# A change to a kernel

A Trainium2 kernel in raw Bass. Each change is traced through the code before it is run; then its result is given, and at the end why.

## The inputs

From the reference program:

~~~python
kernel_name = 'mk_gnn_ffn_d2_gnn_r8_c8ee6a'
~~~

The reference program's inputs, by name, type and shape:

~~~text
x: float32 [6250, 512]
src: int32 [100000]
dst: int32 [100000]
edge_attr_20: float32 [100000, 20]
edge_attr_3: float32 [100000, 3]
edge_weight: float32 [100000]
L0_gnn_W_in2f_s: float32 [128, 128]
L0_gnn_W_in2f_v: float32 [128, 128]
L0_gnn_Wf1: float32 [20, 128]
L0_gnn_bf1: float32 [128]
L0_gnn_Wf2: float32 [128, 768]
L0_gnn_bf2: float32 [768]
L0_gnn_W1_s: float32 [256, 128]
L0_gnn_W1_v: float32 [256, 128]
L0_gnn_W2_s: float32 [128, 128]
L0_gnn_W2_v: float32 [128, 128]
L0_ffn_w_up: float32 [256, 512]
L0_ffn_w_down: float32 [512, 256]
L1_gnn_weight: float32 [512, 512]
L1_gnn_bias: float32 [512]
L1_ffn_router_w: float32 [512, 8]
L1_ffn_router_b: float32 [8]
L1_ffn_W1: float32 [8, 512, 256]
L1_ffn_b1: float32 [8, 256]
L1_ffn_W2: float32 [8, 256, 512]
L1_ffn_b2: float32 [8, 512]
~~~

## The kernel

This version passes the check below. Parts that the changes do not touch are left out, as marked.

~~~python
from contextlib import ExitStack
import numpy as np
import concourse.bass as bass
from concourse import mybir
from concourse.bass import ds
ALU = mybir.AluOpType
ACT = mybir.ActivationFunctionType
AX = mybir.AxisListType
F32 = mybir.dt.float32
F32R = mybir.dt.float32r
BF16 = mybir.dt.bfloat16
I32 = mybir.dt.int32
U32 = mybir.dt.uint32
P = 128
D = 512
N_NODES = 6250
N_EDGES = 100000
N_RBF = 20
FF = 256
N_EXP = 8
NB = -(-N_NODES // P)
# ... lines 22 to 37 stand in the diff
Y0 = float(1.0 / np.sqrt(4.0 * np.pi))
Y1_SCALE = float(np.sqrt(3.0 / (4.0 * np.pi)))
ROUND = 12582912.0
class Link:
    def __init__(self, eng, sem):
        self.eng, self.sem, self.base, self.n = eng, sem, 0, 0
    def __call__(self, ins):
        self.n += 1
        ins.then_inc(self.sem, 1)
        self.eng.wait_ge(self.sem, self.base + self.n)
    def enter(self, i, per):
        self.start, self.per = self.base + self.n, per
        self.base, self.n = self.start + i * per, 0
    def leave(self, count):
        assert self.n == self.per, (self.n, self.per)
        self.base, self.n = self.start + count * self.per, 0
ONE = 4
ONE_DMA = 16
class Space:
# ... lines 57 to 59 left out
    def sb(self, name, shape, dt=F32):
        return self.ctx.enter_context(self.nc.sbuf_tensor(f"{self.tag}_{name}", shape, dt))
    def psum(self, name, shape, dt=F32):
        return self.ctx.enter_context(self.nc.psum_tensor(f"{self.tag}_{name}", shape, dt))
    def sem(self, name):
        return self.ctx.enter_context(self.nc.semaphore(f"{self.tag}_{name}"))
# ... lines 66 to 71 left out
    def prime(self, sp, io, start_word=None):
        for sem in self.sems:
            sp.sem_inc(sem, ONE)
        for k, sem in enumerate(self.dma_sems):
            sp.dma_start(start_word[:, 2 * k:2 * k + 2], io["consts"][:, 0:2]).then_inc(sem, ONE_DMA)
def sort_and_embed(nc, io, shared):
    with ExitStack() as ctx:
        m = Space(nc, ctx, "p1")
        const = m.sb("const", [P, C_END])
        bkt_f = m.sb("bkt_f", [P, NG + 1])
        ident = const[:, C_ID:C_ID + P]
        rec = m.sb("rec", [P, COLS, REC])
        src = m.sb("src", [P, COLS], I32)
        dst = m.sb("dst", [P, COLS], I32)
        work_i = m.sb("work_i", [P, COLS], I32)
        bucket = m.sb("bucket", [P, COLS])
# ... lines 88 to 94 stand in the diff
        total_i = m.sb("total_i", [P, 64], I32)
# ... lines 96 to 104 stand in the diff
        row = m.sb("row", [P, 2, D])
        stats = m.sb("stats", [P, 8])
        mv = m.sb("mv", [P, 4])
        w_s = m.sb("w_s", [P, P])
        w_v = m.sb("w_v", [P, P])
        eps = m.sb("eps", [P, 1])
        ones = m.sb("ones", [P, P])
        zeros = m.sb("zeros", [P, 2 * D])
# ... lines 113 to 119 left out
        ready = m.sem("ready")
        squares = m.sem("squares")
        lengths = m.sem("lengths")
        counted = m.sem("counted")
        summed = m.sem("summed")
        placed = m.sem("placed")
# ... lines 126 to 132 stand in the diff
        stats_ok = m.sem("stats_ok")
        var_ok = m.sem("var_ok")
        std_ok = m.sem("std_ok")
        xn_ok = m.sem("xn_ok")
        turned = m.sem("turned")
        xT_ok = m.sem("xT_ok")
        embedded = m.sem("embedded")
# ... lines 140 to 145 stand in the diff
        def _(sp):
            m.prime(sp, io, start_word)
            sp.dma_start(const[:], io["consts"]).then_inc(loaded, 16)
            sp.dma_start(src[:], io["src"]).then_inc(loaded, 16)
            sp.dma_start(dst[:], io["dst"]).then_inc(loaded, 16)
            sp.dma_start(rec[:], io["edges"]).then_inc(rec_loaded, 16)
# ... lines 152 to 205 stand in the diff
        def _(pe):
            pe.wait_ge(counted, 1)
            nc.tensor.matmul(ps_c[:, 0, 0:64], const[:, C_TRI:C_TRI + P], count[:], start=True, stop=True)
            nc.tensor.matmul(ps_c[:, 1, 0:64], ones[:], count[:], start=True, stop=True).then_inc(summed, 1)
            pe.wait_ge(scaled, 2)
            with pe.Fori(0, NB) as t:
                pe.wait_ge(xn_ok, t + 1)
                for k in range(4):
                    part = xn[:, 0:P] if k == 0 else xn[:, P + k - 1:D:3]
                    mm = nc.tensor.transpose(ps_t[:, k, :], part, ident)
                mm.then_inc(turned, 1)
                pe.wait_ge(xT_ok, t + 1)
                pe.wait_ge(row_ok, ONE + t)
                for k in range(4):
                    mm = nc.tensor.matmul(ps_o[:, k, :], xT[:, k, :], (w_s if k == 0 else w_v)[:],
                                          start=True, stop=True)
                mm.then_inc(embedded, 1)
        @block.scalar
        def _(act):
            act.wait_ge(w_loaded, 32)
            nc.scalar.mul(w_s[:], w_s[:], float(1 / np.sqrt(P))).then_inc(scaled, 1)
# ... lines 227 to 238 stand in the diff
            nc.vector.memset(eps[:], EPS).then_inc(ready, 1)
            nc.vector.memset(zeros[:], 0.0).then_inc(ready, 1)
            link(nc.vector.memset(zero[:], 0.0))
            link(nc.vector.memset(ones[:], 1.0))
            link(nc.vector.memset(pos[:], -1.0))
            link(nc.vector.memset(count[:], 0.0))
            dve.wait_ge(loaded, 48)
            link(nc.vector.tensor_scalar(work_i[:], src[:], 7, None, ALU.arith_shift_right))
            link(nc.vector.tensor_copy(bucket[:], work_i[:]))
            with dve.Fori(0, NBKT) as b:
                link.enter(b, 1)
                link(nc.vector.tensor_scalar(match[:], bucket[:], const[:, ds(C_BKT + b, 1)], 0.0,
                                             ALU.is_equal, ALU.add, accum_out=count[:, ds(b, 1)]))
                link.leave(NBKT)
            nc.vector.memset(before[:], 0.0).then_inc(counted, 1)
            dve.wait_ge(summed, 1)
            link(nc.vector.tensor_scalar(groups[:], ps_c[:, 1, 0:64], float(GE - 1), None, ALU.add))
            link(nc.vector.tensor_copy(total_i[:], groups[:]))
            link(nc.vector.tensor_scalar(total_i[:], total_i[:], 8, None, ALU.arith_shift_right))
            link(nc.vector.tensor_copy(groups[:], total_i[:]))
            link(nc.vector.memset(first[:], 0.0))
# ... lines 260 to 273 stand in the diff
            link(nc.vector.tensor_copy(rec[:, :, R_DST].bitcast(I32), dst[:]))
            link(nc.vector.tensor_tensor(place[:], rec[:, :, R_Y], rec[:, :, R_Y], ALU.mult))
            for k in (1, 2):
                link(nc.vector.tensor_tensor(match[:], rec[:, :, R_Y + k], rec[:, :, R_Y + k], ALU.mult))
                link(nc.vector.tensor_tensor(place[:], place[:], match[:], ALU.add))
            nc.vector.tensor_copy(norm[:], place[:]).then_inc(squares, 1)
            dve.wait_ge(lengths, 1)
            link(nc.vector.reciprocal(norm[:], norm[:]))
# ... lines 282 to 288 stand in the diff
            with dve.Fori(1, NB) as b:
                link.enter(b - 1, 1)
                link(nc.vector.scalar_tensor_tensor(out=bkt_f[:, 1:], in0=const[:, C_GRP:C_GRP + NG],
                                                    scalar=first[:, ds(b, 1)], in1=bkt_f[:, 1:],
                                                    op0=ALU.is_ge, op1=ALU.add))
                link.leave(NB - 1)
            link(nc.vector.tensor_copy(bkt_i[:], bkt_f[:]))
            link(nc.vector.memset(keep[:], 0.0))
            link(nc.vector.tensor_tensor(keep[:, 2:], bkt_f[:, 2:], bkt_f[:, 1:NG], ALU.is_equal))
            def node_tile(t, k, x_count, out_count):
                dve.wait_ge(x_in[k], x_count)
                nc.vector.bn_stats(stats[:, 0:6], xt[:, k, :]).then_inc(stats_ok, 1)
                dve.wait_ge(stats_ok, t + 1)
                dve.sem_inc(shared["passed"], 1)
                nc.vector.bn_aggr(mv[:, 0:2], stats[:, 0:6]).then_inc(var_ok, 1)
                dve.wait_ge(std_ok, t + 1)
                link(nc.vector.reciprocal(mv[:, 3:4], mv[:, 2:3]))
                nc.vector.tensor_scalar(xn[:], xt[:, k, :], mv[:, 0:1], mv[:, 3:4],
                                        ALU.subtract, ALU.mult).then_inc(xn_ok, 1)
                dve.wait_ge(embedded, t + 1)
                if out_count is not None:
                    dve.wait_ge(row_out[k], ONE_DMA + out_count)
                nc.vector.tensor_copy(row[:, k, :], ps_o[:].rearrange("p k f -> p (k f)")).then_inc(row_ok, 1)
            with dve.Fori(0, NB // 2) as t:
                link.enter(t, 2)
                for k in range(2):
                    node_tile(2 * t + k, k, 16 * t + 16, 16 * t)
                link.leave(NB // 2)
            node_tile(NB - 1, 0, 16 * (NB // 2 + 1), 16 * (NB // 2))
def edge_sums(nc, io, shared):
    with ExitStack() as ctx:
        m = Space(nc, ctx, "p2")
        const, bkt_i, keep = shared["const"], shared["bkt_i"], shared["keep"]
        ident = const[:, C_ID:C_ID + P]
        iota = const[:, C_IOTA:C_IOTA + P]
# ... lines 324 to 332 left out
        rec = m.sb("rec", [P, 2, 2, 2, REC])
        feat = m.sb("feat", [P, 2, 2, 2, REC])
        got = m.sb("got", [P, 2, 4, D])
# ... lines 336 to 344 left out
        sums = m.sb("sums", [P, 2, 2 * D])
# ... lines 346 to 356 left out
        passed = shared["passed"]
# ... lines 358 to 371 left out
        def load_records(sp, tile, q, k, sem):
            row = ds(q * 4 * P, 4 * P) if not isinstance(q, int) else slice(q * 4 * P, (q + 1) * 4 * P)
            sp.dma_start(tile[:, k].rearrange("p g j w -> p g (j w)"),
                         io["sorted"][row, :].rearrange("(g p j) w -> p g (j w)", g=2, j=2)).then_inc(sem[k], 16)
        @block.sync
        def _(sp):
# ... lines 378 to 381 left out
            for k in range(2):
                load_records(sp, rec, k, k, rec_in)
# ... lines 384 to 387 left out
            def put_sums(entry, k):
                at = sp.value_load(bkt_i[0:1, ds(entry, 1)], min_val=0, max_val=NB - 1)
                sp.wait_ge(sums_ok, ONE + entry + 1)
                sp.sem_inc(shared["passed"], 1)
                sp.wait_ge(sums_out, ONE_DMA + entry * 16)
                sp.sem_inc(shared["passed"], 1)
                sp.dma_start(io["agg"][ds(at * P, P), :], sums[:, k, :]).then_inc(sums_out, 16)
            with sp.Fori(0, NQ // 2) as i:
                for u in range(2):
# ... lines 397 to 400 left out
                    load_records(sp, rec, 2 * i + u + 2, u, rec_in)
                    put_sums(4 * i + 2 * u + 1, 0)
            put_sums(NG, 1)
            sp.wait_ge(sums_out, ONE_DMA + 16 * (NG + 1))
            for k in range(2):
                sp.wait_ge(rec_in[k], 16 * (NQ // 2 + 1))
                sp.wait_ge(feat_in[k], 16 * (NQ // 2 + 2))
        @block.gpsimd
        def _(pool):
            def gather(k, c):
                nc.gpsimd.indirect_dma_start(
                    out=got[:, k, c, :], out_offset=None, in_=io["table_a"],
                    in_offset=bass.IndirectOffsetOnAxis(
                        ap=rec[:, k, c // 2, c % 2, R_DST:R_DST + 1].bitcast(U32), axis=0)).then_inc(got_in[k][c], 16)
# ... lines 415 to 425 left out
            with pool.Fori(1, NQ // 2) as i:
                for k in range(2):
                    pool.wait_ge(rec_in[k], 16 * i + 16)
                    for c in range(4):
                        pool.wait_ge(msg_ok, ONE + 8 * i + 4 * k + c - 6)
                        pool.sem_inc(passed, 1)
                        gather(k, c)
                    pool.wait_ge(spent, ONE + 8 * i + 4 * k - 3)
                    pool.sem_inc(passed, 1)
                    one_hots(k)
            pool.wait_ge(msg_ok, ONE + NQ * 4 - 3)
            pool.wait_ge(rec_in[0], 16 * (NQ // 2) + 16)
            for c in range(4):
                gather(0, c)
            pool.wait_ge(spent, ONE + 4 * NQ - 3)
            one_hots(0)
        @block.tensor
        def _(pe):
            def turn(k, count):
                pe.wait_ge(feat_in[k], count)
                for c in range(4):
                    mm = nc.tensor.transpose(ps_f[0:N_RBF + 1, c * P:(c + 1) * P],
                                             feat[:, k, c // 2, c % 2, 0:N_RBF + 1], ident)
                mm.then_inc(turned, 1)
# ... lines 450 to 460 left out
            def add_up(q, c, n, group):
# ... lines 462 to 467 left out
                A, B = ps_a[:, g, 0, :], ps_a[:, g, 1, :]
# ... lines 469 to 474 left out
                for k in range(3):
                    mm = nc.tensor.matmul(B[:, (k + 1) * P:(k + 2) * P], m3[:, b, k, :], one,
                                          start=False, stop=last and k == 2, skip_group_check=True)
                mm.then_inc(spent, 1)
            pe.wait_ge(weights, 3)
            for bank in range(2):
                mm = nc.tensor.matmul(ps_a[:, 1, bank, :], blank[:, 0:P], blank[:], start=True, stop=True)
            mm.then_inc(spent, 1)
# ... lines 483 to 500 left out
        def _(act):
# ... lines 502 to 514 left out
            def products(k, chunks, n, count):
                for c in chunks:
# ... lines 517 to 520 left out
                    nc.scalar.mul(dot0[:, k, c, :], got[:, k, c, P:2 * P], word[:, R_Y:R_Y + 1]).then_inc(dot0_ok, 1)
# ... lines 522 to 527 left out
            with act.Fori(0, NQ // 2) as i:
# ... lines 529 to 535 left out
                link.leave(NQ // 2)
        @block.vector
        def _(dve):
            link = Link(dve, link_d)
# ... lines 540 to 545 left out
            link(nc.vector.tensor_scalar(bf2[:, 0:P], bf2[:, 0:P], Y0, None, ALU.mult))
            link(nc.vector.tensor_scalar(bf2[:, 2 * P:3 * P], bf2[:, 2 * P:3 * P], float(1 / np.sqrt(3)), None, ALU.mult))
            link(nc.vector.tensor_scalar(bf2[:, 3 * P:], bf2[:, 3 * P:], Y0, None, ALU.mult))
# ... lines 549 to 563 left out
            def messages(k, c, n, count):
                b = c % 2
                word = rec[:, k, c // 2, b]
                row = got[:, k, c, :]
                dve.wait_ge(spent, ONE + n - 2)
                dve.wait_ge(dot0_ok, n + 1)
                link(nc.vector.scalar_tensor_tensor(out=dot[:, b, :], in0=row[:, 2 * P:3 * P],
                                                    scalar=word[:, R_Y + 1:R_Y + 2], in1=dot0[:, k, c, :],
                                                    op0=ALU.mult, op1=ALU.add))
                link(nc.vector.scalar_tensor_tensor(out=dot[:, b, :], in0=row[:, 3 * P:4 * P],
                                                    scalar=word[:, R_Y + 2:R_Y + 3], in1=dot[:, b, :],
                                                    op0=ALU.mult, op1=ALU.add))
                dve.wait_ge(w_ok, n + 1)
                W = ps_w[:, b, :]
                nc.vector.tensor_tensor(m1[:, c, :], dot[:, b, :], W[:, 2 * P:3 * P], ALU.mult)
                nc.vector.tensor_tensor(m02[:, c], row[:, 0:P].unsqueeze(1).to_broadcast([P, 2, P]),
                                        W[:, 0:2 * P].rearrange("p (j f) -> p j f", j=2), ALU.mult)
                nc.vector.tensor_tensor(m3[:, c], row[:, P:].rearrange("p (j f) -> p j f", j=3),
                                        W[:, 3 * P:].unsqueeze(1).to_broadcast([P, 3, P]),
                                        ALU.mult).then_inc(msg_ok, 1)
            def add_group(k, entry):
                dve.wait_ge(spent, ONE + 2 * entry + 1)
                dve.wait_ge(sums_out, ONE_DMA + 16 * entry)
                dve.wait_ge(sums_ok, ONE + entry)
                nc.vector.scalar_tensor_tensor(
                    out=sums[:, k, :], in0=sums[:, 1 - k, :], scalar=keep[:, ds(entry, 1)],
                    in1=ps_a[:, k].rearrange("p b n -> p (b n)"), op0=ALU.mult, op1=ALU.add).then_inc(sums_ok, 1)
            h_part(0, 1)
            with dve.Fori(0, NQ // 2) as i:
                link.enter(i, 16)
# ... lines 594 to 602 left out
                link.leave(NQ // 2)
            add_group(1, NG)
class Norms:
    def __init__(self, nc, m, tiles, passed):
# ... lines 607 to 611 left out
        self.passed = passed
        self.var_ok = m.sem("var_ok")
        self.std_ok = m.sem("std_ok")
    def tile(self, dve, j, rows):
        dve.sem_inc(self.passed, 1)
        self.nc.vector.bn_stats(self.stats[:, j, :], rows).then_inc(self.stats_ok, 1)
    def scale(self, dve, link, stats_count, batch):
        v, r, t, out, std = (self.small[:, k, :] for k in range(5))
        dve.wait_ge(self.stats_ok, stats_count)
        dve.sem_inc(self.passed, 1)
# ... lines 622 to 628 left out
        link(self.nc.vector.tensor_tensor(t, r, r, ALU.mult))
        link(self.nc.vector.tensor_tensor(t, t, v, ALU.mult))
        link(self.nc.vector.tensor_scalar(t, t, -0.5, 1.5, ALU.mult, ALU.add))
        link(self.nc.vector.tensor_tensor(out, r, t, ALU.mult))
# ... lines 633 to 636 left out
    def apply(self, out, rows, j):
        return self.nc.vector.tensor_scalar(out, rows, self.mv[:, j, 0:1], self.small[:, 3, j:j + 1],
                                            ALU.subtract, ALU.mult)
def node_layers(nc, io, shared):
    with ExitStack() as ctx:
        m = Space(nc, ctx, "p3")
        const, acc = shared["const"], shared["acc"]
# ... lines 644 to 650 stand in the diff
        w2v = m.sb("w2v", [P, P])
        wup = m.sb("wup", [P, 4, FF])
        wdn = m.sb("wdn", [P, 2, D])
        qup = m.sb("qup", [P, 4, FF], BF16)
        qdn = m.sb("qdn", [P, 2, D], BF16)
        wg = m.sb("wg", [P, 4, D])
        bias = m.sb("bias", [P, D])
# ... lines 658 to 663 left out
        xn = m.sb("xn", [P, TB, D])
        tmp = m.sb("tmp", [P, 2, D])
        qb = m.sb("qb", [P, 2, D], BF16)
# ... lines 667 to 669 left out
        row = m.sb("row", [P, 2, D])
        scal = m.sb("scal", [P, 8, TB])
        norms = Norms(nc, m, TB, shared["passed"])
        ps_1 = m.psum("ps_1", [P, 2, 512])
        ps_2 = m.psum("ps_2", [P, 2, 512])
        ps_b = m.psum("ps_b", [P, 2, 1024], BF16)
        ps_3 = m.psum("ps_3", [P, 2, 512])
        x_in = m.sem("x_in")
# ... lines 678 to 684 stand in the diff
        totals = m.sem("totals")
        first_ok = m.primed("first_ok")
        soft_ok = m.sem("soft_ok")
        vT_ok = m.primed("vT_ok")
        sT_ok = m.primed("sT_ok")
        second_ok = m.primed("second_ok")
# ... lines 691 to 699 left out
        xn_ok = m.sem("xn_ok")
# ... lines 701 to 703 left out
        row_ok = m.primed("row_ok")
        row_out = [m.primed_dma(f"row_out{k}") for k in range(2)]
# ... lines 706 to 709 left out
        def uses(i, j):
            return (EVEN if j % 2 == 0 else ODD) * i + j // 2 + 1
        @block.sync
        def _(sp):
            m.prime(sp, io, start_word)
            weights = [(w1s, "w1s"), (w1v, "w1v"), (w2s, "w2s"), (w2v, "w2v"), (wup, "wup"), (wdn, "wdn"), (wg, "wg")]
            for tile, name in weights:
# ... lines 717 to 729 stand in the diff
        def _(pe):
            pe.wait_ge(measured, 1)
            nc.tensor.matmul(ps_1[:, 0, 0:2], onesf[:], wsum[:, 0:2], start=True, stop=True).then_inc(totals, 1)
            pe.wait_ge(scaled, 1)
            pe.wait_ge(ternary, 1)
            with pe.Fori(0, NBATCH) as i:
                t = i * TB
                def back(j):
                    pe.wait_ge(sT_ok, ONE + t + j + 1)
                    pe.wait_ge(vT_ok, ONE + t + j + 1)
                    pe.wait_ge(x1_ok, ONE + t + (j - 1 if j else 0))
                    for k in range(4):
                        mm = nc.tensor.matmul(ps_2[:, j % 2, k * P:(k + 1) * P], sT[:, j % 2, k, :],
                                              (w2s if k == 0 else w2v)[:], start=True, stop=True)
# ... lines 744 to 757 stand in the diff
                        back(j - 1)
                back(TB - 1)
                for j in range(TB):
                    b = j % 2
                    pe.wait_ge(q_ok, t + j + 1)
                    for k in range(4):
                        mm = nc.tensor.transpose(ps_b[:, b, k * P:(k + 1) * P], qb[:, b, k * P:(k + 1) * P], ident_b[:])
                    mm.then_inc(qturn_ok, 1)
                    pe.wait_ge(qT_ok, 2 * t + j + 1)
                    for k in range(4):
                        mm = nc.tensor.matmul(ps_3[:, b, 0:FF], qT[:, b, k, :], qup[:, k, :], start=(k == 0), stop=(k == 3))
                    mm.then_inc(up_ok, 1)
                for j in range(TB):
                    b = j % 2
                    pe.wait_ge(q2_ok, t + j + 1)
                    for k in range(2):
                        mm = nc.tensor.transpose(ps_b[:, b, k * P:(k + 1) * P], qb[:, b, k * P:(k + 1) * P], ident_b[:])
                    mm.then_inc(qturn_ok, 1)
                    pe.wait_ge(qT_ok, 2 * t + TB + j + 1)
                    pe.wait_ge(x2_ok, ONE + t + (j - 1 if j else 0))
                    for k in range(2):
                        mm = nc.tensor.matmul(ps_2[:, b, :], qT[:, b, k, :], qdn[:, k, :], start=(k == 0), stop=(k == 1))
                    mm.then_inc(down_ok, 1)
                for j in range(TB):
                    b = j % 2
                    pe.wait_ge(xn_ok, t + j + 1)
                    for k in range(4):
                        mm = nc.tensor.transpose(ps_3[:, b, k * P:(k + 1) * P], xn[:, j, k * P:(k + 1) * P], ident)
                    mm.then_inc(xturn_ok, 1)
                    pe.wait_ge(xT_ok, t + j + 1)
                    pe.wait_ge(row_ok, ONE + t + (j - 1 if j else 0))
                    for k in range(4):
                        mm = nc.tensor.matmul(ps_1[:, b, :], xT[:, b, k, :], wg[:, k, :], start=(k == 0), stop=(k == 3))
                    mm.then_inc(prod_ok, 1)
        @block.scalar
        def _(act):
            act.wait_ge(w_in, 16 * 8)
            nc.scalar.mul(w1s[:], w1s[:], float(1 / np.sqrt(2 * P)))
            nc.scalar.mul(w1v[:], w1v[:], float(1 / np.sqrt(2 * P)))
# ... lines 797 to 799 left out
            link = Link(act, link_a)
            with act.Fori(0, NBATCH) as i:
                t = i * TB
                link.enter(i, 2 * TB)
                for j in range(TB):
                    b = j % 2
                    act.wait_ge(first_ok, ONE + t + j + 1)
                    act.wait_ge(second_ok, ONE + t + (j - 1 if j else 0))
                    nc.scalar.copy(sT[:, b, 1:4, :], ps_1[:, b, P:].rearrange("p (k n) -> p k n", k=3)).then_inc(vT_ok, 1)
                    act.wait_ge(sT_ok, ONE + t + j)
                    link(nc.scalar.activation(soft[:], ps_1[:, b, 0:P], ACT.Abs))
# ... lines 811 to 813 left out
                for j in range(TB):
# ... lines 815 to 817 left out
                    nc.scalar.copy(qT[:, b], ps_b[:, b, 0:D].rearrange("p (k n) -> p k n", k=4)).then_inc(qT_ok, 1)
# ... lines 819 to 826 left out
                for j in range(TB):
# ... lines 828 to 832 left out
                    act.wait_ge(row_out[b], ONE_DMA + 16 * (uses(i, j) - 1))
                    nc.scalar.copy(row[:, b, :], ps_1[:, b, :]).then_inc(row_ok, 1)
                link.leave(NBATCH)
        @block.gpsimd
        def _(pool):
            pool.wait_ge(w_in, 16 * 8)
            with pool.Fori(0, NB) as t:
                pool.wait_ge(xn_ok, t + 1)
                nc.gpsimd.tensor_tensor(acc[:, ds(t, 1), :], acc[:, ds(t, 1), :], bias[:].unsqueeze(1), ALU.add)\
                  .then_inc(biased, 1)
        @block.vector
        def _(dve):
            link = Link(dve, link_d)
# ... lines 846 to 855 left out
            link(nc.vector.tensor_scalar(wsum[:, 2:4], ps_1[:, 0, 0:2], 1.0 / (D * FF), EPS, ALU.mult, ALU.max))
            link(nc.vector.reciprocal(wsum[:, 4:6], wsum[:, 2:4]))
            for k, w, q in ((0, wup, qup), (1, wdn, qdn)):
                link(nc.vector.tensor_scalar(w[:], w[:], wsum[:, 4 + k:5 + k], ROUND, ALU.mult, ALU.add))
                link(nc.vector.tensor_scalar(w[:], w[:], ROUND, 1.0, ALU.subtract, ALU.min))
                link(nc.vector.tensor_scalar(q[:], w[:], -1.0, None, ALU.max))
            nc.vector.tensor_scalar(wsum[:, 2:4], wsum[:, 2:4], 1.0 / 127.0, None, ALU.mult).then_inc(ternary, 1)
            dve.wait_ge(ternary, 1)
            dve.wait_ge(x_in, 16)
            def scales(a, k):
                link(nc.vector.tensor_scalar(scal[:, a, :], scal[:, a, :], EPS, None, ALU.max))
                link(nc.vector.reciprocal(scal[:, a + 1, :], scal[:, a, :]))
                nc.vector.tensor_scalar(scal[:, a + 1, :], scal[:, a + 1, :], 127.0, None, ALU.mult)
                link(nc.vector.tensor_scalar(scal[:, a + 2, :], scal[:, a, :], wsum[:, 2 + k:3 + k], None, ALU.mult))
            with dve.Fori(0, NBATCH) as i:
# ... lines 871 to 907 left out
                def add_ffn(j):
                    dve.wait_ge(down_ok, ONE + t + j + 1)
                    a = row_of(j)
                    nc.vector.scalar_tensor_tensor(out=a, in0=ps_2[:, j % 2, :], scalar=scal[:, 5, j:j + 1], in1=a,
                                                   op0=ALU.mult, op1=ALU.add).then_inc(x2_ok, 1)
# ... lines 913 to 924 left out
                for j in range(TB):
                    norms.apply(xn[:, j, :], row_of(j), j).then_inc(xn_ok, 1)
                link.leave(NBATCH)
            dve.wait_ge(biased, NB)
def neighbour_sums(nc, io, shared):
    with ExitStack() as ctx:
        m = Space(nc, ctx, "p4")
        const, bkt_i, acc = shared["const"], shared["bkt_i"], shared["acc"]
        passed = shared["passed"]
        iota = const[:, C_IOTA:C_IOTA + P]
        QB = 4
        STEPS = NQ // QB
        rec = m.sb("rec", [P, QB, 2, 2, REC])
# ... lines 938 to 948 left out
        def load_records(sp, q, k):
            row = ds(q * 4 * P, 4 * P) if not isinstance(q, int) else slice(q * 4 * P, (q + 1) * 4 * P)
            sp.dma_start(rec[:, k].rearrange("p g j w -> p g (j w)"),
                         io["sorted"][row, :].rearrange("(g p j) w -> p g (j w)", g=2, j=2)).then_inc(rec_in[k], 16)
# ... lines 953 to 964 left out
        def _(pool):
            def gather(k):
                for c in range(4):
                    nc.gpsimd.indirect_dma_start(
                        out=got[:, k, c, :], out_offset=None, in_=io["table_b"],
                        in_offset=bass.IndirectOffsetOnAxis(
                            ap=rec[:, k, c // 2, c % 2, R_DST:R_DST + 1].bitcast(U32), axis=0)).then_inc(got_in[k], 16)
# ... lines 972 to 974 left out
            with pool.Fori(1, STEPS) as i:
                for k in range(QB):
                    pool.wait_ge(rec_in[k], 16 * i + 16)
                    pool.wait_ge(spent, ONE + 4 * (QB * i + k - QB) + 5)
                    pool.sem_inc(passed, 1)
# ... lines 980 to 1022 left out
def route(nc, io, shared):
    with ExitStack() as ctx:
        m = Space(nc, ctx, "p5a")
        const, acc = shared["const"], shared["acc"]
        ident = const[:, C_ID:C_ID + P]
        place, weight, tile_expert = shared["place"], shared["weight"], shared["tile_expert"]
        TB, E = 7, N_EXP
        NBATCH = NB // TB
# ... lines 1031 to 1034 left out
        zero = m.sb("zero", [P, NB])
# ... lines 1036 to 1060 left out
        x_in = m.sem("x_in")
        link_d = m.sem("link_d")
        xn_ok = m.sem("xn_ok")
# ... lines 1064 to 1072 left out
        scattered = shared["moved"]
        block = ctx.enter_context(nc.Block())
        @block.sync
        def _(sp):
            m.prime(sp, io)
            sp.dma_start(tri[:], io["consts"][:, C_TRI:C_TRI + P]).then_inc(w_in, 16)
            sp.dma_start(tile_no[:], io["consts"][:, C_GRP:C_GRP + NT]).then_inc(w_in, 16)
# ... lines 1080 to 1082 left out
            sp.dma_start(shared["w1"][:], io["ew1"]).then_inc(x_in, 16)
            sp.dma_start(shared["b1"][:], io["b1"].to_broadcast([P, E * FF])).then_inc(x_in, 16)
            sp.wait_ge(x_in, 16 * 2)
        @block.gpsimd
        def _(pool):
            def scatter(j, count):
                pool.wait_ge(rows_ok, count)
                pool.sem_inc(shared["passed"], 1)
                for k in range(2):
                    nc.gpsimd.indirect_dma_start(
                        out=io["packed"], out_offset=bass.IndirectOffsetOnAxis(ap=at[:, j, k:k + 1], axis=0),
                        in_=xn[:, j, :], in_offset=None).then_inc(scattered[j], 16)
# ... lines 1095 to 1097 left out
            for j in range(TB):
                pool.wait_ge(scattered[j], 32 * NBATCH)
        @block.tensor
        def _(pe):
            pe.wait_ge(w_in, 16 * 5)
            with pe.Fori(0, NBATCH) as i:
                t = i * TB
                for j in range(TB):
                    b = j % 2
                    pe.wait_ge(xn_ok, t + j + 1)
                    pe.wait_ge(xT_ok, ONE + t + max(j - 1, 0))
                    for k in range(4):
                        mm = nc.tensor.transpose(ps_t[:, b, k * P:(k + 1) * P], xn[:, j, k * P:(k + 1) * P], ident)
                    mm.then_inc(turned, 1)
# ... lines 1112 to 1131 left out
        def _(dve):
# ... lines 1133 to 1136 left out
            with dve.Fori(0, NBATCH) as i:
# ... lines 1138 to 1146 left out
                for j in range(TB):
                    dve.wait_ge(turned, ONE + t + max(j - TB + 1, 0))
                    norms.apply(xn[:, j, :], row_of(j), j).then_inc(xn_ok, 1)
# ... lines 1150 to 1153 left out
            dve.wait_ge(kept, ONE + NBATCH)
# ... lines 1155 to 1176 left out
            rows, tiles, first, start = (count[:, k, :] for k in range(4))
# ... lines 1178 to 1204 left out
            def send(i, first_batch):
                for j in range(TB):
                    if not first_batch:
                        dve.wait_ge(scattered[j], 32 * i)
# ... lines 1209 to 1211 left out
                    nc.vector.tensor_scalar(xn[:, j, :].unsqueeze(1), acc[:, one, :], norm[:, 0, one], norm[:, 1, one],
                                            ALU.subtract, ALU.mult).then_inc(rows_ok, 1)
# ... lines 1214 to 1221 left out
def logits(pe, nc, ready, count, ps_l, xT, rw, j, done):
    pe.wait_ge(ready, count)
    for k in range(4):
        mm = nc.tensor.matmul(ps_l[:, j * N_EXP:(j + 1) * N_EXP], xT[:, j % 2, k, :], rw[:, k, :],
                              start=(k == 0), stop=(k == 3))
    mm.then_inc(done, 1)
def expert_tiles(nc, io, shared):
    with ExitStack() as ctx:
# ... lines 1230 to 1234 left out
        rows = m.sb("rows", [P, 2, D])
# ... lines 1236 to 1247 left out
        first_ok = m.primed("first_ok")
# ... lines 1249 to 1263 left out
        def _(sp):
            m.prime(sp, io, start_word)
            def load(n, k):
                sp.dma_start(rows[:, k, :], io["packed"][tile_rows(n), :]).then_inc(rows_in[k], 16)
# ... lines 1268 to 1273 left out
            sp.dma_start(b2[:], io["b2"].to_broadcast([P, N_EXP * D])).then_inc(w_in, 16)
# ... lines 1275 to 1284 left out
            for k in range(2):
                sp.wait_ge(y_out[k], ONE_DMA + 16 * N2)
        @block.tensor
        def _(pe):
            def turn(n, k, count):
                pe.wait_ge(rows_in[k], count)
                pe.wait_ge(xT_ok, ONE + n - 1)
                for c in range(4):
                    mm = nc.tensor.transpose(ps_x[:, k, c * P:(c + 1) * P], rows[:, k, c * P:(c + 1) * P], ident)
                mm.then_inc(turned, 1)
            def first_layer(n, k):
# ... lines 1296 to 1298 left out
                for c in range(4):
                    mm = nc.tensor.matmul(ps_h[:, k, 0:FF], xT[:, k, c, :],
                                          w1[:, ds(e, 1), c, :].rearrange("p o f -> p (o f)"),
                                          start=(c == 0), stop=(c == 3))
                mm.then_inc(first_ok, 1)
            def turn_hidden(n, k):
                pe.wait_ge(hid_ok, ONE + n + 1)
                pe.wait_ge(hT_ok, ONE + n - 1)
                for f in range(2):
                    mm = nc.tensor.transpose(ps_g[:, k, f * P:(f + 1) * P], hid[:, k, f * P:(f + 1) * P], ident)
                mm.then_inc(hturned, 1)
            def second_layer(n, k):
# ... lines 1311 to 1313 left out
                for f in range(2):
                    mm = nc.tensor.matmul(ps_y[:, k, :], hT[:, k, f, :],
                                          w2[:, ds(e, 1), f, :].rearrange("p o d -> p (o d)"),
                                          start=(f == 0), stop=(f == 1))
                mm.then_inc(second_ok, 1)
# ... lines 1319 to 1334 left out
        def _(act):
            def copy_rows(n, k):
                act.wait_ge(turned, ONE + n + 1)
                act.wait_ge(first_ok, ONE + n - 1)
# ... lines 1339 to 1359 left out
        def _(dve):
            def first_bias(n, k):
                e = dve.value_load(tile_expert[0:1, at(n)], min_val=0, max_val=N_EXP - 1)
                dve.wait_ge(first_ok, ONE + n + 1)
# ... lines 1364 to 1366 left out
            def second_bias(n, k, out_count):
                e = dve.value_load(tile_expert[0:1, at(n)], min_val=0, max_val=N_EXP - 1)
                dve.wait_ge(second_ok, ONE + n + 1)
                dve.wait_ge(y_out[k], ONE_DMA + 16 * out_count)
                nc.vector.tensor_tensor(y[:, k, :], ps_y[:, k, :], b2[:, ds(e * D, D)], ALU.add).then_inc(y_ok, 1)
# ... lines 1372 to 1380 left out
def combine(nc, io, shared):
    with ExitStack() as ctx:
        m = Space(nc, ctx, "p5c")
        acc, place, weight = shared["acc"], shared["place"], shared["weight"]
        TB = 7
        NBATCH = NB // TB
        pair = m.sb("pair", [P, TB, 2, D])
        at = m.sb("at", [P, TB, 2], U32)
        staged = m.sem("staged")
        got, scattered = shared["moved"], 32 * NBATCH
# ... lines 1391 to 1394 left out
        def _(sp):
            with sp.Fori(0, NBATCH) as i:
                sp.wait_ge(added, (i + 1) * TB)
                sp.dma_start(io["out"][ds(i * TB * P, TB * P), :].rearrange("(t p) d -> p t d", p=P),
                             acc[:, ds(i * TB, TB), :]).then_inc(out_ok, 16)
            sp.wait_ge(out_ok, 16 * NBATCH)
        @block.gpsimd
        def _(pool):
            def gather(i, j, first_batch):
# ... lines 1404 to 1407 left out
                nc.gpsimd.tensor_copy(at[:, j, :].unsqueeze(1), place[:, one, :]).then_inc(staged, 1)
                pool.wait_ge(staged, t + 1)
                pool.sem_inc(shared["passed"], 1)
                for k in range(2):
                    nc.gpsimd.indirect_dma_start(
                        out=pair[:, j, k, :], out_offset=None, in_=io["results"],
                        in_offset=bass.IndirectOffsetOnAxis(ap=at[:, j, k:k + 1], axis=0)).then_inc(got[j], 16)
# ... lines 1415 to 1421 left out
        def _(dve):
            link = Link(dve, link_d)
            with dve.Fori(0, NBATCH) as i:
                link.enter(i, TB)
                for j in range(TB):
                    t = i * TB + j
                    a = acc[:, ds(t, 1), :].rearrange("p o d -> p (o d)")
                    dve.wait_ge(got[j], scattered + 32 * i + 32)
                    link(nc.vector.scalar_tensor_tensor(out=a, in0=pair[:, j, 0, :], scalar=weight[:, 0, ds(t, 1)],
                                                        in1=a, op0=ALU.mult, op1=ALU.add))
                    nc.vector.scalar_tensor_tensor(out=a, in0=pair[:, j, 1, :], scalar=weight[:, 1, ds(t, 1)],
                                                   in1=a, op0=ALU.mult, op1=ALU.add).then_inc(added, 1)
# ... lines 1434 to 1437 left out
        shared["place"] = m.sb("place", [P, NB, 2], U32)
# ... lines 1439 to 1448 left out
def program(nc, io):
    with ExitStack() as ctx:
        m = Space(nc, ctx, "all")
        shared = {
            "const": m.sb("const", [P, C_KEPT]),
            "bkt_i": m.sb("bkt_i", [P, NG + 1], I32),
            "keep": m.sb("keep", [P, NG + 1]),
            "passed": m.sem("passed"),
# ... lines 1457 to 1512 left out
    io = {k[3:]: nc.dram_tensor(k, v.shape, mybir.dt.from_np(v.dtype), kind="ExternalInput").ap()
          for k, v in arrays.items()}
    for k, shape in SCRATCH.items():
        io[k] = nc.dram_tensor(k, shape, F32).ap()
# ... lines 1517 to 1520 left out
~~~

## The check

Each version is built for the chip and then run in the instruction-level simulator with its race detector on. The run must end, and the outputs must be finite and agree with the reference within bounds. A version can fail by a data race, a semaphore race, a deadlock, NaN or inf, wrong values, a read of memory that it has not written, or a refusal by the build. The simulator fills memory that was never written with NaN and refuses most reads of bytes that still belong to an earlier tile.

## Change 1, to the kernel above

~~~diff
--- before.py
+++ after.py
@@ -22,16 +22,19 @@
 NPAD = NB * P
 COLS = 8 * (-(-N_EDGES // (8 * P)))
 EPAD = COLS * P
+PIECE = 16 * 7
+N_PIECES = COLS // PIECE
+PAD_J = 64
 NBKT = NB + 1
 GC = 2
 GE = GC * P
 NG = 2 * (-(-((N_EDGES + NB * (GE - 1)) // GE) // 2))
 NQ = NG // 2
 NG_ROWS = NG + 8
-assert EPAD - N_EDGES <= 2 * GE and NQ % 2 == 0
+assert EPAD - N_EDGES <= 2 * GE and NQ % 4 == 0 and COLS % PIECE == 0 and NG_ROWS * GE % (PAD_J * P) == 0
 NT = 2 * (-(-((2 * NPAD + N_EXP * (P - 1)) // P) // 2))
 REC = 32
-R_ONE, R_Y, R_CUT, R_TGT, R_DST = 20, 21, 24, 25, 26
+R_ONE, R_Y, R_CUT, R_TGT, R_DST, R_PLACE = 20, 21, 24, 25, 26, 27
 C_ID, C_IOTA, C_KEPT = 0, 128, 256
 C_TRI, C_BKT, C_GRP, C_END = 256, 384, 448, 448 + NG + 8
 EPS = 1e-5
@@ -88,7 +91,6 @@
         match = m.sb("match", [P, COLS])
         place = m.sb("place", [P, COLS])
         pos = m.sb("pos", [P, COLS])
-        pos_u = m.sb("pos_u", [P, COLS], U32)
         zero = m.sb("zero", [P, COLS])
         count = m.sb("count", [P, 64])
         before = m.sb("before", [P, 64])
@@ -96,9 +98,9 @@
         groups = m.sb("groups", [P, 64])
         first = m.sb("first", [P, 64])
         norm = m.sb("norm", [P, COLS])
-        pad = m.sb("pad", [P, 4, REC])
+        pad = m.sb("pad", [P, PAD_J, REC])
+        matched = m.sb("matched", [P, PIECE])
         stage = m.sb("stage", [P, 2, 8, REC])
-        stage_at = m.sb("stage_at", [P, 2, 8], U32)
         xt = m.sb("xt", [P, 2, D])
         xn = m.sb("xn", [P, D])
         xT = m.sb("xT", [P, 4, P])
@@ -126,7 +128,8 @@
         cleared = m.sem("cleared")
         pad_made = m.sem("pad_made")
         padded = m.sem("padded")
-        staged = m.sem("staged")
+        link_s = m.sem("link_s")
+        staged = [m.sem(f"staged{k}") for k in range(2)]
         scattered = [m.sem(f"scattered{k}") for k in range(2)]
         x_in = [m.sem(f"x_in{k}") for k in range(2)]
         x_free = m.sem("x_free")
@@ -140,6 +143,7 @@
         row_ok = m.primed("row_ok")
         row_out = [m.primed_dma(f"row_out{k}") for k in range(2)]
         scaled = m.sem("scaled")
+        N_PAD = NG_ROWS * GE // (PAD_J * P)
         start_word = m.sb("start_word", [P, 2 * len(m.dma_sems)])
         block = ctx.enter_context(nc.Block())
         @block.sync
@@ -152,54 +156,39 @@
             sp.dma_start(w_s[:], io["w_in_s"]).then_inc(w_loaded, 16)
             sp.dma_start(w_v[:], io["w_in_v"]).then_inc(w_loaded, 16)
             sp.wait_ge(pad_made, 2)
-            with sp.Fori(0, NG_ROWS // 2) as g:
-                sp.dma_start(io["sorted"][ds(g * 4 * P, 4 * P), :].rearrange("(p j) w -> p (j w)", j=4),
+            with sp.Fori(0, N_PAD) as g:
+                sp.dma_start(io["sorted"][ds(g * PAD_J * P, PAD_J * P), :].rearrange("(p j) w -> p (j w)", j=PAD_J),
                              pad[:].rearrange("p j w -> p (j w)")).then_inc(padded, 16)
-            sp.wait_ge(ready, 2)
-            with sp.Fori(0, NB) as b:
-                sp.dma_start(io["agg"][ds(b * P, P), :], zeros[:]).then_inc(cleared, 16)
-            with sp.Fori(0, NT // 2) as b:
-                sp.dma_start(io["packed"][ds(b * 2 * P, 2 * P), :].rearrange("(p j) w -> p (j w)", j=2),
-                             zeros[:]).then_inc(cleared, 16)
+            def load_stage(q, k):
+                col = q * 16 + k * 8
+                cols = slice(col, col + 8) if isinstance(q, int) else ds(col, 8)
+                sp.dma_start(stage[:, k], rec[:, cols, :]).then_inc(staged[k], 16)
+            sp.wait_ge(placed, 1)
+            load_stage(0, 0)
+            load_stage(0, 1)
+            with sp.Fori(1, COLS // 16) as q:
+                sp.wait_ge(placed, q + 1)
+                for k in range(2):
+                    sp.wait_ge(scattered[k], q * 128)
+                    sp.sem_inc(shared["passed"], 1)
+                    load_stage(q, k)
             for k in range(2):
-                sp.dma_start(xt[:, k, :], io["x"][k * P:(k + 1) * P, :]).then_inc(x_in[k], 16)
-            with sp.Fori(0, (NB - 1) // 2) as t:
-                for k in range(2):
-                    sp.wait_ge(row_ok, ONE + 2 * t + k + 1)
-                    sp.dma_start(io["table_a"][ds((2 * t + k) * P, P), :],
-                                 row[:, k, :]).then_inc(row_out[k], 16)
-                    sp.wait_ge(xn_ok, 2 * t + k + 1)
-                    sp.dma_start(xt[:, k, :], io["x"][ds((2 * t + 2 + k) * P, P), :]).then_inc(x_in[k], 16)
-            sp.wait_ge(row_ok, ONE + NB)
-            sp.dma_start(io["table_a"][(NB - 1) * P:NB * P, :], row[:, 0, :]).then_inc(row_out[0], 16)
-            sp.wait_ge(row_out[0], ONE_DMA + 16 * (NB // 2 + 1))
-            sp.wait_ge(row_out[1], ONE_DMA + 16 * (NB // 2))
-            sp.wait_ge(x_in[1], 16 * (NB // 2 + 1))
-            sp.wait_ge(cleared, 16 * (NB + NT // 2))
+                sp.wait_ge(staged[k], (COLS // 16) * 16)
         @block.gpsimd
         def _(pool):
             nc.gpsimd.memset(pad[:], 0.0).then_inc(pad_made, 1)
             pool.wait_ge(pad_made, 1)
             nc.gpsimd.memset(pad[:, :, R_Y:R_Y + 1], 1.0).then_inc(pad_made, 1)
-            pool.wait_ge(placed, 1)
-            pool.wait_ge(padded, 16 * (NG_ROWS // 2))
-            def scatter(q, k):
-                col = q * 16 + k * 8
-                cols = slice(col, col + 8) if isinstance(q, int) else ds(col, 8)
-                nc.gpsimd.tensor_copy(stage[:, k], rec[:, cols, :]).then_inc(staged, 1)
-                nc.gpsimd.tensor_copy(stage_at[:, k], pos_u[:, cols]).then_inc(staged, 1)
-                pool.wait_ge(staged, q * 4 + k * 2 + 2)
-                pool.sem_inc(shared["passed"], 1)
-                for c in range(8):
-                    nc.gpsimd.indirect_dma_start(
-                        out=io["sorted"], out_offset=bass.IndirectOffsetOnAxis(ap=stage_at[:, k, c:c + 1], axis=0),
-                        in_=stage[:, k, c, :], in_offset=None).then_inc(scattered[k], 16)
-            scatter(0, 0)
-            scatter(0, 1)
-            with pool.Fori(1, COLS // 16) as q:
+            pool.wait_ge(padded, 16 * N_PAD)
+            with pool.Fori(0, COLS // 16) as q:
                 for k in range(2):
-                    pool.wait_ge(scattered[k], q * 128)
-                    scatter(q, k)
+                    pool.wait_ge(staged[k], 16 * q + 16)
+                    pool.sem_inc(shared["passed"], 1)
+                    for c in range(8):
+                        nc.gpsimd.indirect_dma_start(
+                            out=io["sorted"], out_offset=bass.IndirectOffsetOnAxis(
+                                ap=stage[:, k, c, R_PLACE:R_PLACE + 1].bitcast(U32), axis=0),
+                            in_=stage[:, k, c, :], in_offset=None).then_inc(scattered[k], 16)
             for k in range(2):
                 pool.wait_ge(scattered[k], (COLS // 16) * 128)
         @block.tensor
@@ -227,12 +216,36 @@
             nc.scalar.mul(w_v[:], w_v[:], float(1 / np.sqrt(P))).then_inc(scaled, 1)
             act.wait_ge(squares, 1)
             nc.scalar.activation(norm[:], norm[:], ACT.Sqrt).then_inc(lengths, 1)
-            act.wait_ge(ready, 1)
-            with act.Fori(0, NB) as t:
+            act.wait_ge(ready, 2)
+            with act.Fori(0, NB) as b:
+                act.dma_start(io["agg"][ds(b * P, P), :], zeros[:]).then_inc(cleared, 16)
+            with act.Fori(0, NT // 2) as b:
+                act.dma_start(io["packed"][ds(b * 2 * P, 2 * P), :].rearrange("(p j) w -> p (j w)", j=2),
+                              zeros[:]).then_inc(cleared, 16)
+            for k in range(2):
+                act.dma_start(xt[:, k, :], io["x"][k * P:(k + 1) * P, :]).then_inc(x_in[k], 16)
+            def node_tile(t, k):
                 act.wait_ge(var_ok, t + 1)
                 nc.scalar.activation(mv[:, 2:3], mv[:, 1:2], ACT.Sqrt, bias=eps[:]).then_inc(std_ok, 1)
                 act.wait_ge(turned, t + 1)
                 nc.scalar.copy(xT[:], ps_t[:]).then_inc(xT_ok, 1)
+            def table_rows(t, k):
+                act.wait_ge(row_ok, ONE + t + 1)
+                rows = slice(t * P, (t + 1) * P) if isinstance(t, int) else ds(t * P, P)
+                act.dma_start(io["table_a"][rows, :], row[:, k, :]).then_inc(row_out[k], 16)
+            with act.Fori(0, (NB - 1) // 2) as i:
+                for k in range(2):
+                    t = 2 * i + k
+                    node_tile(t, k)
+                    act.wait_ge(xn_ok, t + 1)
+                    act.dma_start(xt[:, k, :], io["x"][ds((t + 2) * P, P), :]).then_inc(x_in[k], 16)
+                    table_rows(t, k)
+            node_tile(NB - 1, 0)
+            table_rows(NB - 1, 0)
+            act.wait_ge(row_out[0], ONE_DMA + 16 * (NB // 2 + 1))
+            act.wait_ge(row_out[1], ONE_DMA + 16 * (NB // 2))
+            act.wait_ge(x_in[1], 16 * (NB // 2 + 1))
+            act.wait_ge(cleared, 16 * (NB + NT // 2))
         @block.vector
         def _(dve):
             link = Link(dve, link_d)
@@ -260,14 +273,6 @@
             link(nc.vector.tensor_tensor_scan(first[:, 1:64], groups[:, 0:63], zero[:, 0:63], 0.0, ALU.add, ALU.add))
             link(nc.vector.scalar_tensor_tensor(out=before[:], in0=first[:], scalar=float(GE), in1=ps_c[:, 0, 0:64],
                                                 op0=ALU.mult, op1=ALU.add))
-            with dve.Fori(0, NBKT) as b:
-                link.enter(b, 4)
-                link(nc.vector.tensor_scalar(match[:], bucket[:], const[:, ds(C_BKT + b, 1)], None, ALU.is_equal))
-                link(nc.vector.tensor_tensor_scan(place[:], match[:], zero[:], before[:, ds(b, 1)], ALU.add, ALU.add))
-                link(nc.vector.tensor_tensor(place[:], place[:], match[:], ALU.mult))
-                link(nc.vector.tensor_tensor(pos[:], pos[:], place[:], ALU.add))
-                link.leave(NBKT)
-            link(nc.vector.tensor_copy(pos_u[:], pos[:]))
             dve.wait_ge(rec_loaded, 16)
             link(nc.vector.tensor_scalar(work_i[:], src[:], P - 1, None, ALU.bitwise_and))
             link(nc.vector.tensor_copy(rec[:, :, R_TGT], work_i[:]))
@@ -282,7 +287,22 @@
             for k in range(3):
                 link(nc.vector.scalar_tensor_tensor(out=rec[:, :, R_Y + k], in0=rec[:, :, R_Y + k], scalar=Y1_SCALE,
                                                     in1=norm[:], op0=ALU.mult, op1=ALU.mult))
-            nc.vector.memset(zero[:], 0.0).then_inc(placed, 1)
+            step = Link(dve, link_s)
+            with dve.Fori(0, N_PIECES) as w:
+                cols = ds(w * PIECE, PIECE)
+                with dve.Fori(0, NBKT) as b:
+                    step.base, step.n = (w * NBKT + b) * 5, 0
+                    step(nc.vector.tensor_scalar(match[:, 0:PIECE], bucket[:, cols], const[:, ds(C_BKT + b, 1)], None,
+                                                 ALU.is_equal))
+                    step(nc.vector.tensor_tensor_scan(place[:, 0:PIECE], match[:, 0:PIECE], zero[:, 0:PIECE],
+                                                      before[:, ds(b, 1)], ALU.add, ALU.add))
+                    nc.vector.tensor_tensor(matched[:], place[:, 0:PIECE], match[:, 0:PIECE], ALU.mult)\
+                      .then_inc(link_s, 1)
+                    step.n += 1
+                    step(nc.vector.tensor_copy(before[:, ds(b, 1)], place[:, PIECE - 1:PIECE]))
+                    step(nc.vector.tensor_tensor(pos[:, cols], pos[:, cols], matched[:], ALU.add))
+                dve.sem_inc(shared["passed"], 1)
+                nc.vector.tensor_copy(rec[:, cols, R_PLACE].bitcast(U32), pos[:, cols]).then_inc(placed, PIECE // 16)
             bkt_i, keep = shared["bkt_i"], shared["keep"]
             nc.vector.tensor_copy(shared["const"][:], const[:, 0:C_KEPT])
             link(nc.vector.memset(bkt_f[:], 0.0))
@@ -644,7 +664,7 @@
         ident = const[:, C_ID:C_ID + P]
         TB = 7
         NBATCH = NB // TB
-        agg = m.sb("agg", [P, 2, 2 * D])
+        agg = m.sb("agg", [P, TB, 2 * D])
         w1s = m.sb("w1s", [P, 2, P])
         w1v = m.sb("w1v", [P, 2, P])
         w2s = m.sb("w2s", [P, P])
@@ -678,7 +698,7 @@
         w_in = m.sem("w_in")
         link_d = m.sem("link_d")
         link_a = m.sem("link_a")
-        agg_in = [m.sem(f"agg_in{k}") for k in range(2)]
+        agg_in = [m.sem(f"agg_in{k}") for k in range(TB)]
         scaled = m.sem("scaled")
         measured = m.sem("measured")
         ternary = m.sem("ternary")
@@ -717,13 +737,24 @@
                 sp.dma_start(tile[:], io[name]).then_inc(w_in, 16)
             sp.dma_start(bias[:], io["gnn_bias"].to_broadcast([P, D])).then_inc(w_in, 16)
             sp.dma_start(acc[:], io["x"][0:NPAD, :].rearrange("(t p) d -> p t d", p=P)).then_inc(x_in, 16)
-            with sp.Fori(0, NBATCH) as i:
-                for j in range(TB):
-                    sp.wait_ge(first_ok, ONE + i * TB + (j - 1 if j else 0))
-                    sp.dma_start(agg[:, j % 2, :], io["agg"][ds((i * TB + j) * P, P), :]).then_inc(agg_in[j % 2], 16)
-                for j in range(TB):
-                    sp.wait_ge(row_ok, ONE + i * TB + j + 1)
-                    sp.dma_start(io["table_b"][ds((i * TB + j) * P, P), :], row[:, j % 2, :]).then_inc(row_out[j % 2], 16)
+            def load_sums(t, j):
+                rows = slice(t * P, (t + 1) * P) if isinstance(t, int) else ds(t * P, P)
+                sp.dma_start(agg[:, j, :], io["agg"][rows, :]).then_inc(agg_in[j], 16)
+            def store_rows(t, j):
+                sp.wait_ge(row_ok, ONE + t + 1)
+                rows = slice(t * P, (t + 1) * P) if isinstance(t, int) else ds(t * P, P)
+                sp.dma_start(io["table_b"][rows, :], row[:, j % 2, :]).then_inc(row_out[j % 2], 16)
+            for j in range(TB):
+                load_sums(j, j)
+            with sp.Fori(0, NBATCH - 1) as i:
+                for j in range(TB):
+                    sp.wait_ge(first_ok, ONE + i * TB + j + 1)
+                    sp.sem_inc(shared["passed"], 1)
+                    load_sums((i + 1) * TB + j, j)
+                for j in range(TB):
+                    store_rows(i * TB + j, j)
+            for j in range(TB):
+                store_rows((NBATCH - 1) * TB + j, j)
             for k in range(2):
                 sp.wait_ge(row_out[k], ONE_DMA + 16 * NBATCH * (EVEN, ODD)[k])
         @block.tensor
@@ -744,14 +775,16 @@
                     mm.then_inc(second_ok, 1)
                 for j in range(TB):
                     b = j % 2
-                    pe.wait_ge(agg_in[b], 16 * uses(i, j))
+                    pe.wait_ge(agg_in[j], 16 * i + 16)
+                    if j == 0:
+                        pe.wait_ge(row_ok, ONE + t)
                     pe.wait_ge(sT_ok, ONE + t + (j - 1 if j else 0))
                     pe.wait_ge(vT_ok, ONE + t + (j - 1 if j else 0))
                     for k in range(2):
-                        nc.tensor.matmul(ps_1[:, b, 0:P], w1s[:, k, :], agg[:, b, k * D:k * D + P],
+                        nc.tensor.matmul(ps_1[:, b, 0:P], w1s[:, k, :], agg[:, j, k * D:k * D + P],
                                          start=(k == 0), stop=(k == 1), skip_group_check=True)
                     for k in range(2):
-                        mm = nc.tensor.matmul(ps_1[:, b, P:], w1v[:, k, :], agg[:, b, k * D + P:(k + 1) * D],
+                        mm = nc.tensor.matmul(ps_1[:, b, P:], w1v[:, k, :], agg[:, j, k * D + P:(k + 1) * D],
                                               start=(k == 0), stop=(k == 1), skip_group_check=True)
                     mm.then_inc(first_ok, 1)
                     if j:
~~~

### Trace

1. Hunks in order.
 - Constants: `PIECE`, `N_PIECES`, `PAD_J`, `R_PLACE = 27`, and more asserts.
 - p1 buffers: `pos_u` and `stage_at` go, `pad` grows, `matched` comes.
 - p1 semaphores: `link_s` is new and `staged` becomes two.
 - SP: larger pad stores; `stage` loads replace clears, x loads and table stores.
 - Pool: it scatters without copying first, with offsets from `stage`.
 - ACT: takes the clears, `xt` loads and `table_a` stores.
 - DVE: the position loop moves after the record fields and runs by piece; `placed` rises by 7.
 - p3: `agg` and `agg_in` become `TB` deep, SP loads one batch ahead, PE gains a `row_ok` wait.

2. Constants. NB = 49, COLS = 784, EPAD = 100352, N_PIECES = 7, NBKT = 50. 112495 // 256 = 439, so NG = 440, NQ = 220, NG_ROWS = 448. The asserts: 352 ≤ 512, 220 % 4 = 0, 784 % 112 = 0, 114688 % 8192 = 0. All hold, and N_PAD = 14.

3. Pad stores: 14 × 8192 rows = 114688, equal to the old 224 × 512. All pad rows are alike, so the new row grouping changes nothing. Pool waits `padded` for 16 × 14, the full total, before any scatter, so pad rows cannot land over records.

4. Does the piecewise scan give the old positions? Piece 0, bucket b: `place` starts from `before[b]`, and `before[:, ds(b, 1)]` then takes `place[:, 111]`, the start plus matches so far. Piece 1 continues from there, and piece 6 ends at the old total. `pos` gains `place*match` onto -1. The values are identical.

5. Are the DVE dependences held? With base 5(50w+b): the compare waits base+1, the scan base+2, and the product increments without a wait. The copy to `before` reads only `place`, ready by then. Its `step` waits base+4, which needs all four increments, product included. The add to `pos` reads `matched` only after that, and waits base+5. Next trip, base is five higher; the last trip ends at 1750. No read of `matched` or `before` precedes its completed write, which matters because the Trainium skill's vector page says the drain does not make a same-engine read-after-write safe.

6. Reused scratch: `match` and `place` held squared lengths. `norm` is copied from `place` with `squares`, and DVE waits `lengths`, which ACT raises after `squares`. That old read is finished. `zero` is cleared under `link` early; the deleted second memset was only a carrier for `placed`.

7. Does SP read `rec` too early? All fields, `R_DST`, `R_TGT` and the scaled `R_Y`, are written under `link` before the piece loop. `rec[:, cols, R_PLACE]` reads `pos` after base+5 of bucket 49, and its completion adds 7 to `placed`. SP trip q needs q+1: q = 0..6 use columns 0..111 and need 1..7; q = 7 needs 8 and gets 14; q = 48 needs 49 = 7×7. DVE meanwhile writes only later columns. An increment of 7 on a compute instruction is unusual: the overview page of the Trainium skill speaks of steps of 1. Whether 7 is refused is not stated there; `sem_inc(sem, ONE)` adds 4, but as a sequencer operation, so some doubt stays.

8. `stage` slots. Load q = 0 fills both; Pool waits `staged[k]` ≥ 16, then issues eight scatters, `scattered[k]` = 128. SP trip 1 waits 128 before reloading. Middle trip 24 waits 3072; the last, 48, waits 6144. Each load of one k is issued after the previous one was consumed, so `staged[k]` never has two DMAs in flight. The skill's DMA page warns about sharing there, and the two-semaphore split meets it. Offsets come from `stage[..., R_PLACE]` bitcast to U32, the form `gather` uses with `R_DST`; the scatter also stores that word into `sorted` column 27, which no printed reader uses. The float-to-U32 conversion is still done by DVE, as for `pos_u`.

9. ACT's stream. It waits `ready` ≥ 2, so `eps` and `zeros` are written. Then 49 + 53 clears, then x tiles 0 and 1. Is there a cycle? For t = 0: DVE has x, gives `var_ok`; ACT gives `std_ok`; DVE gives `xn_ok`; PE transposes; ACT copies `xT`; ACT issues x tile 2 after `xn_ok` 1, then waits `row_ok` 4+1. PE's matmuls need `xT_ok` 1 and `row_ok` 4, both present; DVE then needs `row_out[0]` ≥ 16, primed. No wait points forward. At t = 2, DVE needs `row_out[0]` ≥ 32, a store ACT issued at t = 0.

10. End of ACT: t = 48 uses `x_in[0]` = 16×25, from 1 + 24 loads. `row_out[0]` gets 25 stores on top of 16, `row_out[1]` 24, `x_in[1]` 25, `cleared` 16×102. Each final wait equals its count. The x load for t+2 overwrites `xt[:, k]` only after `xn_ok` t+1, the last reader of that tile.

11. SP no longer waits for those; ACT does, so every DMA still has a waiter in the block. `pad`, `staged` and `scattered` are drained by Pool and SP. Nothing is left in flight.

12. p3 loads. First batch fills slots 0..6. In trip i, slot j is reloaded after `first_ok` ≥ ONE + 7i + j + 1, raised by PE's last matmul on that slot; the page on TensorE says matmuls complete in program order. PE waits `agg_in[j]` ≥ 16i + 16: 16 at i = 0, 64 at i = 3, 112 at i = 6. Seven loads per slot: one plus six.

13. Which order was lost with SP's old sequence? Formerly a batch's first `agg` load came after SP had waited every `row_ok` of the previous batch, so PE could not overwrite `ps_1` while ACT copied it to `row`. Loads now run ahead, so that path is gone. Could bank 0 or 1 collide? PE now has `if j == 0: pe.wait_ge(row_ok, ONE + t)`, which requires all 7i row copies before either bank is written. That covers j = 1 also, and replaces the lost order in full.

14. Deadlock in p3: SP stores batch i after `first_ok` of batch i, which does not need those stores. ACT's row copy waits `row_out`, fed by those stores. PE batch i+1 needs `row_ok` of batch i and the loads SP issued before them. The final batch is stored by the trailing loop, and `row_out` totals stay the same.

15. Space. p1: `pad` +7680, `matched` +448, less 3200; `rec` at 100352 bytes with nine 3136-byte tiles and the rest come to about 165 KB, well under. p3: `agg` grows 20480 bytes; the printed buffers, with `acc` taken as 49 rows of 2 KiB, reach about 184 KB out of about 208 KiB. Lines 658 to 663 and 667 to 669 are left out, so that total cannot be formed exactly.

16. Weighing. No fault was followed to a failure. The riskiest new access is PE's early write of `ps_1` in the next batch, closed by `pe.wait_ge(row_ok, ONE + t)`; next is SP's read of `rec`, closed by `placed` at 7 per piece. Remaining doubts are the step of 7 and unseen p3 buffers, both build matters. The forecast is a pass.

Verdict before the run: it passes the check (chance of passing: 83 in 100).

### Result

The version passed the check.

## Why change 1 passed

A near version failed with a data race:

~~~text
PsumBankConflict: PSUM bank conflict (core 0): Activation READ(p3_ps_1) and the earlier PE WRITE(p3_ps_1) both use PSUM bank 0, partitions 0-31, and nothing orders them: the earlier instruction is PE instruction #8751 and engine Activation is only synchronized with PE instructions through #8747.
Prior Instruction I-1778 :  PE Matmult out=[dt.float32@p3_ps_1_set+128:[[1024, 128], [1, 384]]] in=[dt.float32@p3_agg_set+640:[[7168, 128], [1, 384]], dt.float32@p3_w1v_set+128:[[256, 128], [1, 128]]] start_tensor_calc=False stop_tensor_calc=True tile_size=(128, 128) tile_position=(0, 0)  update:S[p3_first_ok]++1
[cut]
~~~

From that version to this one:

~~~diff
--- before.py
+++ after.py
@@ -777,4 +777,6 @@
                     b = j % 2
                     pe.wait_ge(agg_in[j], 16 * i + 16)
+                    if j == 0:
+                        pe.wait_ge(row_ok, ONE + t)
                     pe.wait_ge(sT_ok, ONE + t + (j - 1 if j else 0))
                     pe.wait_ge(vT_ok, ONE + t + (j - 1 if j else 0))
~~~

The place most likely to break is the batch boundary in `node_layers`. ACT may still be copying the last rows out of `ps_1` while PE starts the next batch's matmuls there. Before the change, SP waited for every `row_ok` of a batch before it issued the next batch's `agg` loads, and PE waited on `agg_in`, so PE was held indirectly. SP now loads a batch ahead, gated by `first_ok`, so `agg_in` no longer implies that the row copies are done.

PE's product loop waits only up to `ONE + t + (j - 1 if j else 0)`. At j = 6 this leaves the copy of j = 6 (bank 0) open. The added `pe.wait_ge(row_ok, ONE + t)` requires all 7i copies before either bank is rewritten.

The near version lacks only that wait. Its message names PE #8751, the matmul that updates `p3_first_ok`, with ACT synchronized through #8747. The printed `first_ok` group has four matmuls, so #8747 is likely the last product matmul of j = 6, and the read is likely `nc.scalar.copy(row[:, b, :], ps_1[:, b, :])`.

The deciding rule, from the message and the Trainium skill's PSUM page, is that two engines' accesses to one bank and quadrant must be ordered.

The trace in hindsight. The forecast was right. Step 13 decided it: it found the order lost with SP's old sequence and closed it with `pe.wait_ge(row_ok, ONE + t)`, the very line the near version lacks. The recounted figures hold: NG = 440, 14 pad stores, 1750 link increments, 102 clears, `agg_in` at 16, 64 and 112, and 20480 bytes of growth. Step 15 rested partly on left-out buffer lines, as it said. The pass settles for the build and simulator both open doubts, the increment of 7 in step 7 and the space in step 15. Behaviour on a chip is not run.

To carry over. When loads are moved ahead of stores on a queue, check which waits they carried for other engines, and whether each PSUM bank's next writer still waits for the bank's last reader, here at the batch boundary.
